# A change to a kernel

A Trainium2 kernel in raw Bass. Each change is traced through the code before it is run; then its result is given, and at the end why.

## The inputs

From the reference program:

~~~python
kernel_name = 'mk_recurrent_d1_jaxref_r8_0770d9'
_drawn_inputs = setup_inputs
def setup_inputs(seed: int=0):
    np.random.seed(seed)
    _w = jnp.asarray
    def _L0_attn_setup():
        import jax, jax.numpy as jnp
        import numpy as np
        K_FACTOR = 0.5
        key = jax.random.key(seed)
        k1, k2, k3, k4 = jax.random.split(key, 4)
        B, S, H, I = (1, 256, 512, 1376)
        x = jax.random.normal(k1, (B, S, H), dtype=jnp.float32)
        w_gate = jax.random.normal(k2, (I, H), dtype=jnp.float32) * 0.02
        w_up = jax.random.normal(k3, (I, H), dtype=jnp.float32) * 0.02
        w_down = jax.random.normal(k4, (H, I), dtype=jnp.float32) * 0.02
        return {'x': x, 'w_gate': w_gate, 'w_up': w_up, 'w_down': w_down}
    _L0_attn_in = _L0_attn_setup()
    def _L0_ffn_setup():
        import jax, jax.numpy as jnp
        import numpy as np
        DIM = 512
        INTER = 128
        E = 16
        GROUPS = 4
        LIM = 2
        K = 2
        SHARED_INTER = 2 * INTER
        SCALE = 1.0
        key = jax.random.key(seed)
        ks = jax.random.split(key, 16)
        def n(k, shape, s=0.02):
            return jax.random.normal(k, shape, jnp.float32) * s
        return {'x': jax.random.normal(ks[0], (1, 256, DIM), jnp.float32), 'router_w': n(ks[1], (DIM, E)), 'router_b': n(ks[2], (E,)), 'router_bias': n(ks[3], (E,), 1.0), 'ew1': n(ks[4], (E, DIM, INTER)), 'eb1': n(ks[5], (E, INTER)), 'ew2': n(ks[6], (E, DIM, INTER)), 'eb2': n(ks[7], (E, INTER)), 'ew3': n(ks[8], (E, INTER, DIM)), 'eb3': n(ks[9], (E, DIM)), 'sw1': n(ks[10], (DIM, SHARED_INTER)), 'sb1': n(ks[11], (SHARED_INTER,)), 'sw2': n(ks[12], (DIM, SHARED_INTER)), 'sb2': n(ks[13], (SHARED_INTER,)), 'sw3': n(ks[14], (SHARED_INTER, DIM)), 'sb3': n(ks[15], (DIM,))}
    _L0_ffn_in = _L0_ffn_setup()
    _d = {'L0_attn_x': _L0_attn_in['x'], 'L0_attn_w_gate': _L0_attn_in['w_gate'], 'L0_attn_w_up': _L0_attn_in['w_up'], 'L0_attn_w_down': _L0_attn_in['w_down'], 'L0_ffn_router_w': _L0_ffn_in['router_w'], 'L0_ffn_router_b': _L0_ffn_in['router_b'], 'L0_ffn_router_bias': _L0_ffn_in['router_bias'], 'L0_ffn_ew1': _L0_ffn_in['ew1'], 'L0_ffn_eb1': _L0_ffn_in['eb1'], 'L0_ffn_ew2': _L0_ffn_in['ew2'], 'L0_ffn_eb2': _L0_ffn_in['eb2'], 'L0_ffn_ew3': _L0_ffn_in['ew3'], 'L0_ffn_eb3': _L0_ffn_in['eb3'], 'L0_ffn_sw1': _L0_ffn_in['sw1'], 'L0_ffn_sb1': _L0_ffn_in['sb1'], 'L0_ffn_sw2': _L0_ffn_in['sw2'], 'L0_ffn_sb2': _L0_ffn_in['sb2'], 'L0_ffn_sw3': _L0_ffn_in['sw3'], 'L0_ffn_sb3': _L0_ffn_in['sb3']}
    _x0 = _d['L0_attn_x']
    _d['L0_attn_x'] = jax.random.normal(jax.random.fold_in(jax.random.key(seed), 1), (4, 256, 512), dtype=_x0.dtype)
    del _x0
    return _d
def setup_inputs(seed=0):
    import zlib
    import numpy as np
    out = dict(_drawn_inputs(seed))
    spreads = {}
    factors = {}
    for name, (base, spread) in spreads.items():
        noise = np.random.default_rng([zlib.crc32(name.encode()), seed]).standard_normal(out[name].shape)
        drawn = base * np.exp(spread * noise) if base else spread * noise
        out[name] = jnp.asarray(drawn.astype(out[name].dtype))
    for name, factor in factors.items():
        out[name] = (out[name] * factor).astype(out[name].dtype)
    return out
~~~

## The kernel

This version passes the check below. Parts that the changes do not touch are left out, as marked.

~~~python
from contextlib import ExitStack
import concourse.bass as bass
from concourse import mybir
F32 = mybir.dt.float32
F32R = mybir.dt.float32r
BF16 = mybir.dt.bfloat16
I32 = mybir.dt.int32
ALU = mybir.AluOpType
ACT = mybir.ActivationFunctionType
AX_X = mybir.AxisListType.X
P = 128
EPS = 1e-5
GROUPS, GROUP_LIMIT, TOP_K = 4, 2, 2
KEEP_FACTOR = 0.5
BIG = 3e38
BANK = 512
def gated_block_kernel(nc, x, w_gate_t, w_up_t, w_down_t, router_w, router_b, router_bias, expert_w12,
                       expert_w3b, expert_b3, shared_w12, shared_b12, shared_w3, shared_b3, out):
    T, H = x.shape
    I = w_gate_t.shape[1]
    E = router_w.shape[1]
    M = P
    SM = shared_w3.shape[0]
    NT = T // P
    HC = H // P
    IC = -(-I // P)
    I_LAST = I - (IC - 1) * P
    SC = SM // P
    N_DROP = int(KEEP_FACTOR * I)
    PER_GROUP = E // GROUPS
    FULL = T * TOP_K // P
    SLOT_TILES = FULL + E
    SLOTS = SLOT_TILES * P
    PAIRS, FULL_PAIRS = SLOT_TILES // 2, FULL // 2
    W12 = 2 * HC * M
    W3B = H + 2
    PIECES = [(a, min(a + BANK, I)) for a in range(0, I, BANK)]
    NP_ = len(PIECES)
# ... lines 39 to 46 stand in the diff
            return ctx.enter_context(nc.sbuf_tensor(name, shape, dt))
        def sem(name):
            return ctx.enter_context(nc.semaphore(name))
        bank = [ctx.enter_context(nc.psum_tensor(f"bank{i}", [P, BANK], F32)) for i in range(8)]
        xn_rows = nc.dram_tensor("xn_rows", [T, H], F32).ap()
        slot_token_dram = nc.dram_tensor("slot_token_dram", [SLOTS, 1], I32).ap()
        slot_y = nc.dram_tensor("slot_y", [SLOTS, H], F32).ap()
        def overlay(*layouts):
            made = []
            for layout in layouts[:-1]:
                with ExitStack() as phase:
                    made += [phase.enter_context(nc.sbuf_tensor(n, shape, dt)) for n, shape, dt in layout]
            return made + [sb(n, shape, dt) for n, shape, dt in layouts[-1]]
        W_SIZE = max(HC * I, IC * H)
        w_high = sb("w_high", [P, W_SIZE], F32R)
# ... lines 62 to 70 stand in the diff
        sb12 = sb("sb12", [P, 2 * SC])
        rw = sb("rw", [P, HC, E])
        rw_high = sb("rw_high", [P, HC, E], F32R)
# ... lines 74 to 87 stand in the diff
        xn = mag_rows[:, 0:NT * H].rearrange("p (t h) -> p t h", t=NT)
        shT = sb("shT", [P, SC, T])
        gateT = sb("gateT", [E + 1, T])
        ident = sb("ident", [P, P])
        before = sb("before", [P, P])
# ... lines 93 to 135 left out
        low = [sb(f"low{h}", [P, 2, HALF]) for h in range(2)]
        high = [sb(f"high{h}", [P, 2, HALF]) for h in range(2)]
        cur = [sb(f"cur{h}", [P, 2, HALF]) for h in range(2)]
        sums = [sb(f"sums{h}", [P, HALF]) for h in range(2)]
        signs = [sb(f"signs{h}", [P, HALF]) for h in range(2)]
        span = sb("span", [P, 2, HALF])
        step_a = sb("step_a", [P, HALF])
# ... lines 143 to 149 stand in the diff
        cnt = sb("cnt", [P, HALF])
        thr = sb("thr", [P, HALF], I32)
        cand = sb("cand", [P, HALF], I32)
        add = sb("add", [P, HALF], I32)
# ... lines 154 to 156 left out
        work = sb("work", [P, I])
        junk = work[:].bitcast(BF16)[:, 0:I]
        eq = work[:].bitcast(BF16)[:, I:2 * I]
        act_junk = sb("act_junk", [P, I], BF16)
        ties = act_junk[:].bitcast(mybir.dt.int16)
        sil = sb("sil", [P, 2, P])
        hT = sb("hT", [P, 2, P])
        y_sb = sb("y_sb", [P, 2, H])
# ... lines 165 to 167 left out
        names = """const_ready x_loaded0 x_loaded1 router_loaded gate_w_loaded0 gate_w_loaded1 gate_w_loaded2
            up_w_loaded0 up_w_loaded1 up_w_loaded2 shared_loaded down_w_loaded
            ln_var ln_root xn_ready xn_stored xnT_psum xnT_high_ready xnT_split w_high_ready w_split
            rw_high_ready rw_split sw12_high_ready sw12_split wd_high_ready wd_split
# ... lines 172 to 178 stand in the diff
            up_psum su_ready sdT_psum sdT_high_ready sdT_split down_psum z_psum yk_loaded0 yk_loaded1
            x_again0 x_again1 mix_ready g_ready o_ready out_stored0 out_stored1 dve_step""".split()
        S = {n: sem(n) for n in names}
        pair_of = lambda n: [S[n + "0"], S[n + "1"]]
# ... lines 183 to 185 left out
        thr_ready, act_counted = pair_of("thr_ready"), pair_of("act_counted")
        gate_w_loaded = [S[f"gate_w_loaded{c}"] for c in range(NP_)]
        up_w_loaded = [S[f"up_w_loaded{c}"] for c in range(NP_)]
        bad_ready, bad_summed, fall_step = pair_of("bad_ready"), pair_of("bad_summed"), pair_of("fall_step")
        GATE_UNITS = [(t, 0) for t in range(HALF)] + [(t, c) for t in range(HALF) for c in range(1, NP_)] + \
                     [(t, c) for t in range(HALF, NT) for c in range(NP_)]
        tile_done = lambda t: max(n for n, u in enumerate(GATE_UNITS) if u[0] == t) + 1
        xnT_bank = lambda t: bank[(3, 4, 6, 7)[t % 4]][:].rearrange("p (k m) -> p k m", k=HC)
        def extra(eng):
            eng.wait_ge(S["lists_ready"], 1)
            return eng.value_load(extra_pairs[0:1, 0:1], min_val=0, max_val=PAIRS - FULL_PAIRS)
        block = ctx.enter_context(nc.Block())
        @block.sync
        def _(sp):
# ... lines 200 to 214 left out
            sp.dma_start(sw12_raw[:], shared_w12.rearrange("(k p) n -> p k n", p=P)).then_inc(S["shared_loaded"], 16)
# ... lines 216 to 220 left out
            sp.dma_start(slot_y[FULL * P:SLOTS, :].rearrange("(j p) n -> p j n", p=P),
                         y_sb[:, 0:1, :].to_broadcast([P, SLOT_TILES - FULL, H])).then_inc(S["y_zeroed"], 16)
            def load_w12(j, b):
                e = sp.value_load(tile_expert[0:1, bass.ds(j, 1)], min_val=0, max_val=E - 1)
                sp.dma_start(w12[:, b, :], expert_w12[bass.ds(e * P, P), :]).then_inc(w12_loaded[b], 16)
                return e
            def load_w3b(e, b):
                sp.dma_start(w3b[:, b, :], expert_w3b[bass.ds(e * P, P), :]).then_inc(w3b_loaded[b], 16)
# ... lines 229 to 242 left out
            sp.wait_ge(S["gate_psum"], NT * NP_)
            for c, (a, b) in enumerate(PIECES):
                sp.dma_start(proj(w_raw)[:, :, a:b], w_up_t[:, a:b].rearrange("(k p) n -> p k n", p=P)
# ... lines 246 to 252 stand in the diff
            sp.dma_start(down(w_raw)[:, 0:IC - 1, :], w_down_t[0:(IC - 1) * P, :].rearrange("(k p) n -> p k n", p=P)
                         ).then_inc(S["down_w_loaded"], 16)
            sp.dma_start(down(w_raw)[0:I_LAST, IC - 1, :], w_down_t[(IC - 1) * P:I, :]).then_inc(S["down_w_loaded"], 16)
            with sp.Fori(1, FULL_PAIRS) as p:
                next_pair(p)
            with sp.Fori(0, PAIRS - FULL_PAIRS) as q:
                with sp.If(q < n_extra):
                    next_pair(q + FULL_PAIRS)
            last = n_extra * 2 + FULL
# ... lines 262 to 264 left out
            for b in range(2):
                sp.wait_ge(y_stored[b], (n_extra + FULL_PAIRS) * 16)
# ... lines 267 to 277 left out
        def _(pool):
# ... lines 279 to 287 left out
            pool.affine_select(out=ident[:], in_=ident[:], compare_op=ALU.not_equal, fill=1.0, base=0,
                               pattern=[[-1, P]], channel_multiplier=1).then_inc(S["const_ready"], 1)
            pool.affine_select(out=before[:], in_=ones[:], compare_op=ALU.is_gt, fill=0.0, base=0,
# ... lines 291 to 304 left out
            pool.wait_ge(S["shared_psum"], 4 * SC)
# ... lines 306 to 309 left out
                    out=xg[:, j % 2, :], out_offset=None, in_=xn_rows,
                    in_offset=bass.IndirectOffsetOnAxis(ap=slot_token[:, j:j + 1], axis=0)
                ).then_inc(xg_loaded[j % 2], 16)
# ... lines 313 to 323 stand in the diff
                    for b in range(2):
                        gather_tokens(FULL + 2 * q + b)
            pool.wait_ge(S["all_y_stored"], 1)
# ... lines 327 to 335 left out
        def _(act):
            unit = [0]
            def silu_gate():
# ... lines 339 to 343 left out
                if unit[0] == tile_done(HALF - 1):
                    act.wait_ge(S["w_split"], NP_)
                nc.scalar.activation(s[:, t, a:b], bank[unit[0] % NP_][:, 0:b - a], ACT.Silu).then_inc(S["s_ready"], 1)
                unit[0] += 1
                if t < HALF and c == NP_ - 1:
                    magnitude(0, t)
            def magnitude(h, i):
# ... lines 351 to 355 left out
                nc.scalar.activation(mag[:, i, :], s[:, t, :], ACT.Abs, accum_out=sums[h][:, i:i + 1]
                                     ).then_inc(S["mag_ready"], 1)
            def high_piece(src, c):
                a, b = PIECES[c]
# ... lines 360 to 379 stand in the diff
                                     ACT.Sqrt).then_inc(S["ln_root"], 1)
            def transposed_high(t):
                act.wait_ge(S["xnT_psum"], t + 1)
                nc.scalar.activation(xnT_high[:, :, t * P:(t + 1) * P], xnT_bank(t),
# ... lines 384 to 392 left out
            for c in range(1, NP_):
# ... lines 394 to 411 left out
            nc.scalar.activation(sw12_high[:], sw12_raw[:], ACT.Copy).then_inc(S["sw12_high_ready"], 1)
            for t in range(HALF, NT):
                for _ in range(NP_):
# ... lines 415 to 426 stand in the diff
                nc.scalar.activation(ssil[:, u % 2, :], bank[(3, 6)[u % 2]][:], ACT.Silu,
                                     bias=sb12[:, c:c + 1]).then_inc(S["ssil_ready"], 1)
# ... lines 429 to 439 stand in the diff
            def silu_h(j, b, loaded):
                act.wait_ge(w3b_loaded[b], loaded)
                act.wait_ge(S["h_psum"], j + 1)
                nc.scalar.activation(sil[:, b, :], bank[2 + b][:, 0:P], ACT.Silu,
                                     bias=w3b[:, b, H:H + 1]).then_inc(S["sil_ready"], 1)
            def copy_y(j, b, stored):
                act.wait_ge(S["y_psum"], j + 1)
# ... lines 447 to 474 stand in the diff
                    pair(q + FULL_PAIRS)
            def product_high(t):
                for q in range(3):
                    n = min(4, IC - 4 * q)
# ... lines 479 to 481 left out
                    nc.scalar.activation(sdT_high[:, t % 2, 4 * q * P:(4 * q + n) * P],
                                         bank[3 * (t % 2) + q][:, 0:n * P], ACT.Copy).then_inc(S["sdT_high_ready"], 1)
            act.wait_ge(S["s_masked"], NT)
            product_high(0)
            act.wait_ge(S["y_psum"], n_extra * 2 + FULL)
            act.wait_ge(y_stored[1], n_extra * 16 + (FULL_PAIRS - 1) * 16)
# ... lines 488 to 496 left out
        def _(dve):
            V = nc.vector
            steps = [0]
            def step(ins):
                steps[0] += 1
                ins.then_inc(S["dve_step"], 1)
                dve.wait_ge(S["dve_step"], steps[0])
            def link(ins, sem_, at):
                ins.then_inc(sem_, 1)
                dve.wait_ge(sem_, at)
            def low_piece(src, c, done):
                a, b = PIECES[c]
                dve.wait_ge(S["w_high_ready"], done)
                V.tensor_tensor(proj(w_low)[:, :, a:b], src[:, :, a:b], proj(w_high)[:, :, a:b].bitcast(F32),
                                ALU.subtract).then_inc(S["w_split"], 1)
            def transposed_low(t):
                dve.wait_ge(S["xnT_high_ready"], t + 1)
                V.tensor_tensor(xnT_low[:, :, t * P:(t + 1) * P], xnT_bank(t),
                                xnT_high[:, :, t * P:(t + 1) * P].bitcast(F32), ALU.subtract).then_inc(S["xnT_split"], 1)
            def normalise(b):
# ... lines 517 to 534 left out
                for t in range(b * HALF, (b + 1) * HALF):
                    V.tensor_scalar(xn[:, t, :], x_in[:, t, :], mv[:, t, 0:1], ln[:, 1, t:t + 1], ALU.subtract,
                                    ALU.mult).then_inc(S["xn_ready"], 1)
# ... lines 538 to 544 left out
            V.tensor_tensor(rw_low[:], rw[:], rw_high[:].bitcast(F32), ALU.subtract).then_inc(S["rw_split"], 1)
# ... lines 546 to 557 left out
            V.tensor_tensor(tmp_t[:], sc_t[:], over_e(red[:]), ALU.subtract).then_inc(S["exp_in"], 1)
# ... lines 559 to 584 left out
            for k in range(TOP_K):
                step(V.tensor_tensor(tmp_t[:], pick[k][:], sc_t[:], ALU.mult))
                step(V.tensor_reduce(val[k][:], tmp_t[:], AX_X, ALU.add))
            step(V.tensor_tensor(tmp_t[:], pick[0][:], over_e(val[0][:]), ALU.mult))
            step(V.tensor_tensor(msk_t, pick[1][:], over_e(val[1][:]), ALU.mult))
# ... lines 590 to 598 left out
            step(V.tensor_scalar(tiles_i[:], run_t[:], float(P - 1), None, ALU.add))
            step(V.tensor_scalar(tiles_i[:], tiles_i[:], P.bit_length() - 1, None, ALU.arith_shift_right))
            step(V.tensor_copy(tiles_f[:], tiles_i[:]))
            step(V.tensor_tensor_scan(tiles_end[:], zero1[:].to_broadcast([P, E]), tiles_f[:], 0.0, ALU.add, ALU.add))
            step(V.tensor_tensor(first_tile[:], tiles_end[:], tiles_f[:], ALU.subtract))
            step(V.tensor_scalar(run_t[:], first_tile[:], float(P), None, ALU.mult))
            step(V.tensor_tensor(pos_t, pos_t, over_t(run_t[:]), ALU.add))
            for k in range(TOP_K):
                step(V.tensor_tensor(tmp_t[:], pick[k][:], pos_t, ALU.mult))
                step(V.tensor_reduce(slot_f[:], tmp_t[:], AX_X, ALU.add))
# ... lines 609 to 611 left out
                step(V.tensor_scalar(slot_f[:], slot_f[:], float(SLOT_TILES), None, ALU.mult))
                step(V.scalar_tensor_tensor(list_at[k][:], slot_bf[:], float(1 - P * SLOT_TILES), slot_f[:],
                                            ALU.mult, ALU.add))
            step(V.tensor_scalar(extra_pairs[:], tiles_end[:, E - 1:E], float(1 - FULL), None, ALU.add))
            step(V.tensor_scalar(extra_pairs[:], extra_pairs[:], 1, None, ALU.arith_shift_right))
            step(V.tensor_tensor(te_cmp, first_tile[:, None, :].to_broadcast([P, SLOT_TILES, E]),
                                 iota_j[:, :, None].to_broadcast([P, SLOT_TILES, E]), ALU.is_le))
            step(V.tensor_reduce(te_f[:], te_cmp, AX_X, ALU.add))
# ... lines 620 to 625 left out
            V.tensor_tensor(sw12_low[:], sw12_raw[:], sw12_high[:].bitcast(F32), ALU.subtract).then_inc(S["sw12_split"], 1)
            def search_start(h):
                dve.wait_ge(S["mag_ready"], (h + 1) * HALF)
                step(V.memset(low[h][:], 0.0))
                step(V.memset(high[h][:], 0.9 * I))
                step(V.tensor_scalar(high[h][:, 0, :], sums[h][:], 2.001 / I, None, ALU.mult))
                V.tensor_scalar(cur[h][:, 0, :], sums[h][:], 0.79 / I, None, ALU.mult).then_inc(thr_ready[h], 1)
                dve.wait_ge(thr_ready[h], 1)
            def count(h, i, at=None):
                ins = V.tensor_scalar(junk, mag[:, i, :], cur[h][:, 0, i:i + 1], None, ALU.is_le, ALU.add,
                                      accum_out=cur[h][:, 1, i:i + 1])
                step(ins) if at is None else link(ins, S["dve_step"], at)
            def narrow(h, n_round, at=None):
                n = [0]
# ... lines 640 to 647 stand in the diff
                done(V.tensor_scalar(span[:], c, float(N_DROP), BIG, ALU.is_lt, ALU.mult))
                done(V.tensor_tensor(span[:], span[:], cur[h][:], ALU.max))
                done(V.tensor_tensor(high[h][:], high[h][:], span[:], ALU.min))
                done(V.tensor_tensor(span[:], high[h][:], low[h][:], ALU.subtract))
                done(V.tensor_scalar(step_a[:], span[:, 1, :], 1.0, None, ALU.add))
                done(V.reciprocal(step_a[:], step_a[:]))
                done(V.scalar_tensor_tensor(step_b[:], low[h][:, 1, :], -(N_DROP + 0.5 * WINDOW + 0.75), span[:, 0, :],
                                            ALU.add, ALU.mult))
                done(V.tensor_tensor(step_b[:], step_b[:], step_a[:], ALU.mult))
                V.tensor_tensor(cur[h][:, 0, :], low[h][:, 0, :], step_b[:], ALU.subtract).then_inc(thr_ready[h], 1)
                dve.wait_ge(thr_ready[h], n_round + 2)
            NARROW = 11
            def largest_counted(h, i):
                step(V.scalar_tensor_tensor(work[:], mag[:, i, :], low[h][:, 0, i:i + 1], mag[:, i, :], ALU.is_le, ALU.mult))
# ... lines 662 to 679 stand in the diff
                n_bad = dve.value_load(bad_i[h][0:1, 0:1], min_val=0, max_val=T)
                F = fall_step[h]
                with dve.If(n_bad > 0):
                    link(V.memset(bit_f[:], float(2 ** (BITS - 1))), F, 1)
                    link(V.memset(thr[:], 0), F, 2)
                    with dve.Fori(0, BITS) as bit:
                        at = bit * (HALF + 5) + 2
                        link(V.tensor_copy(bit_i[:], bit_f[:]), F, at + 1)
                        link(V.tensor_tensor(cand[:], thr[:], bit_i[:].to_broadcast([P, HALF]), ALU.bitwise_or), F, at + 2)
                        for i in range(HALF):
                            link(V.tensor_scalar(junk, mag[:, i, :], cand[:, i:i + 1].bitcast(F32), None, ALU.is_lt,
                                                 ALU.add, accum_out=cnt[:, i:i + 1]), F, at + 3 + i)
                        link(V.tensor_scalar(add[:], cnt[:], float(N_DROP), bit_f[:], ALU.is_lt, ALU.mult), F, at + HALF + 3)
                        link(V.tensor_tensor(thr[:], thr[:], add[:], ALU.bitwise_or), F, at + HALF + 4)
                        link(V.tensor_scalar(bit_f[:], bit_f[:], 0.5, None, ALU.mult), F, at + HALF + 5)
                    at = BITS * (HALF + 5) + 2
                    thr_f = thr[:].bitcast(F32)
                    for i in range(HALF):
                        link(V.tensor_scalar(junk, mag[:, i, :], thr_f[:, i:i + 1], None, ALU.is_lt, ALU.add,
                                             accum_out=cnt[:, i:i + 1]), F, at + 1 + i)
                    at += HALF + 1
                    link(V.tensor_scalar(need[:], cnt[:], -1.0, float(N_DROP), ALU.mult, ALU.add), F, at)
                    for i in range(HALF):
                        th = thr_f[:, i:i + 1]
# ... lines 704 to 716 stand in the diff
                c, half = u // 2, u % 2
                dve.wait_ge(S["ssil_ready"], u + 1)
                dve.wait_ge(S["shared_psum"], 2 * u + 2)
                V.scalar_tensor_tensor(shT[:, c, half * BANK:(half + 1) * BANK], bank[(4, 7)[u % 2]][:],
                                       sb12[:, SC + c:SC + c + 1], ssil[:, u % 2, :],
                                       ALU.add, ALU.mult).then_inc(S["shT_ready"], 1)
            def multiply_up(t):
                if t >= HALF:
                    dve.wait_ge(S["mag_ready"], t + 1)
                for c, (a, b) in enumerate(PIECES):
                    dve.wait_ge(S["up_psum"], t * NP_ + c + 1)
                    V.tensor_tensor(s[:, t, a:b], s[:, t, a:b], bank[3 * (t % 2) + c][:, 0:b - a],
                                    ALU.mult).then_inc(S["su_ready"], 1)
            search_start(0)
            for n in range(ROUNDS):
                search_round(0, n)
                if n >= 2:
                    mul_shared(n - 2)
                    if n >= 3:
# ... lines 736 to 796 stand in the diff
                        mul_h(q * 2 + (FULL + b), b)
            def product_low(t):
                for q in range(3):
                    n = min(4, IC - 4 * q)
                    dve.wait_ge(S["sdT_high_ready"], 3 * t + q + 1)
                    cols = slice(4 * q * P, (4 * q + n) * P)
                    V.tensor_tensor(sdT_low[:, t % 2, cols], bank[3 * (t % 2) + q][:, 0:n * P],
                                    sdT_high[:, t % 2, cols].bitcast(F32), ALU.subtract).then_inc(S["sdT_split"], 1)
            def mix_experts(t):
# ... lines 806 to 810 left out
                step(V.scalar_tensor_tensor(mix, yk[0][:, b, :], val[0][:, t:t + 1], bank[7][:], ALU.mult, ALU.add))
                V.scalar_tensor_tensor(mix, yk[1][:, b, :], val[1][:, t:t + 1], mix, ALU.mult,
                                       ALU.add).then_inc(S["mix_ready"], 1)
            def finish(t):
# ... lines 815 to 819 left out
                step(V.tensor_tensor(o_sb[:, b, :], g, bank[6][:], ALU.mult))
# ... lines 821 to 829 left out
        def _(pe):
            TE = nc.tensor
            pe.wait_ge(S["const_ready"], 9)
            def product3(dst, stat_high, stat_low, mov_high, mov_low, first, last):
                TE.matmul(dst, stat_high, mov_high, start=first, stop=False)
                TE.matmul(dst, stat_high, mov_low, start=False, stop=False)
                return TE.matmul(dst, stat_low, mov_high, start=False, stop=last)
            def transpose_rows(t):
# ... lines 838 to 840 left out
                for k in range(HC):
                    ins = TE.transpose(xnT_bank(t)[:, k, :], xn[:, t, k * P:(k + 1) * P], ident[:])
                ins.then_inc(S["xnT_psum"], 1)
            def project(t, c, dst):
                a, b = PIECES[c]
                for k in range(HC):
                    rows = slice(t * P, (t + 1) * P)
                    ins = product3(dst[:, 0:b - a], xnT_high[:, k, rows], xnT_low[:, k, rows],
# ... lines 849 to 852 left out
            for n, (t, c) in enumerate(GATE_UNITS):
# ... lines 854 to 859 left out
                if n >= NP_:
                    pe.wait_ge(S["s_ready"], n - NP_ + 1)
                project(t, c, bank[n % NP_]).then_inc(S["gate_psum"], 1)
# ... lines 863 to 887 left out
            for u in range(2 * SC):
                c, half = u // 2, u % 2
                for m in range(2):
# ... lines 891 to 893 left out
                    for k in range(HC):
                        rows, cols = slice(c * P, (c + 1) * P), slice(half * BANK, (half + 1) * BANK)
                        ins = product3(dst[:], sw12_high[:, m * HC + k, rows], sw12_low[:, m * HC + k, rows],
                                       xnT_high[:, k, cols], xnT_low[:, k, cols], k == 0, k == HC - 1)
                    ins.then_inc(S["shared_psum"], 1)
            for t in range(NT):
                for c in range(NP_):
                    if t == 0:
                        pe.wait_ge(S["w_split"], NP_ + c + 1)
                        if c == 0:
                            pe.wait_ge(S["s_ready"], NT * NP_)
                    elif t == 1:
                        pe.wait_ge(S["shT_ready"], 2 * SC)
                    else:
                        pe.wait_ge(S["su_ready"], (t - 2) * NP_ + c + 1)
# ... lines 909 to 914 left out
            def project_h(j, b, loaded):
                pe.wait_ge(S["xgT_ready"], j + 1)
                pe.wait_ge(w12_loaded[b], loaded)
                for m in range(2):
                    for k in range(HC):
                        ins = TE.matmul(bank[2 + b][:, m * P:(m + 1) * P], w12[:, b, (m * HC + k) * M:(m * HC + k + 1) * M],
                                        xgT[:, b, k * P:(k + 1) * P], start=(k == 0), stop=(k == HC - 1))
                ins.then_inc(S["h_psum"], 1)
            def project_y(j, b, emptied):
                pe.wait_ge(S["hT_ready"], j + 1)
                if emptied is not None:
                    pe.wait_ge(S["y_ready"], emptied)
                TE.matmul(bank[4 + b][:], hT[:, b, :], w3b[:, b, 0:H], start=True,
                          stop=True).then_inc(S["y_psum"], 1)
            def pair(p, first=False):
                for b in range(2):
                    transpose_xg(p * 2 + b, b, p * 16 + 16)
                if not first:
                    project_y(p * 2 - 1, 1, None if isinstance(p, int) and p == 1 else p * 2 - 2)
                for b in range(2):
                    project_h(p * 2 + b, b, p * 16 + 16)
                project_y(p * 2, 0, None if first else p * 2 - 1)
            n_extra = extra(pe)
            pe.wait_ge(S["su_ready"], NT * NP_)
            pair(0, first=True)
            pair(1)
            with pe.Fori(2, FULL_PAIRS) as p:
                pair(p)
            with pe.Fori(0, PAIRS - FULL_PAIRS) as q:
                with pe.If(q < n_extra):
                    pair(q + FULL_PAIRS)
            def transpose_products(t):
                for q in range(3):
                    if t >= 2:
                        pe.wait_ge(S["sdT_split"], 3 * (t - 2) + q + 1)
                    for k in range(4 * q, min(4 * q + 4, IC)):
# ... lines 951 to 953 left out
            pe.wait_ge(S["s_masked"], NT)
            pe.wait_ge(S["hT_ready"], n_extra * 2 + (FULL - 1))
            transpose_products(0)
            pe.wait_ge(S["hT_ready"], n_extra * 2 + FULL)
            pe.wait_ge(S["y_ready"], n_extra * 2 + (FULL - 2))
            TE.matmul(bank[5][:], hT[:, 1, :], w3b[:, 1, 0:H], start=True, stop=True).then_inc(S["y_psum"], 1)
            for t in range(NT):
# ... lines 961 to 964 left out
                for k in range(SC):
                    TE.matmul(bank[7][:], shT[:, k, t * P:(t + 1) * P], sw3[:, k, :], start=(k == 0), stop=False)
                TE.matmul(bank[7][:], gateT[:, t * P:(t + 1) * P], b3_all[:], start=False, stop=True).then_inc(S["z_psum"], 1)
                if t == 0:
# ... lines 969 to 975 stand in the diff
                    a, b = CHUNKS[k]
                    if k % 4 == 0:
                        pe.wait_ge(S["sdT_split"], 3 * t + k // 4 + 1)
                    cols = slice(k * P, (k + 1) * P)
                    ins = product3(bank[6][:], sdT_high[0:b - a, t % 2, cols], sdT_low[0:b - a, t % 2, cols],
                                   down(w_high)[0:b - a, k, :], down(w_low)[0:b - a, k, :], k == 0, k == IC - 1)
                ins.then_inc(S["down_psum"], 1)
def kernel(L0_attn_x, L0_attn_w_gate, L0_attn_w_up, L0_attn_w_down, L0_ffn_router_w, L0_ffn_router_b,
# ... lines 984 to 989 left out
    B, S_, H = x.shape
    ew1, ew2, ew3 = (np.asarray(w) for w in (L0_ffn_ew1, L0_ffn_ew2, L0_ffn_ew3))
    E, _, M = ew1.shape
    def by_partition(w):
        return w.reshape(E, H // P, P, M).transpose(0, 2, 1, 3).reshape(E * P, H // P * M)
    eb = [np.asarray(b).reshape(E * M, 1) for b in (L0_ffn_eb1, L0_ffn_eb2)]
    expert_w12 = np.concatenate([by_partition(ew1), by_partition(ew2)], axis=1)
    expert_w3b = np.concatenate([ew3.reshape(E * M, H), *eb], axis=1)
    sb1, sb2 = (np.asarray(b).reshape(-1, P).T for b in (L0_ffn_sb1, L0_ffn_sb2))
    arrays = {
        "x": x.reshape(B * S_, H),
# ... lines 1001 to 1012 left out
        "shared_b3": np.asarray(L0_ffn_sb3).reshape(1, H),
# ... lines 1014 to 1017 left out
    out = nc.dram_tensor("out", (B * S_, H), F32, kind="ExternalOutput").ap()
    gated_block_kernel(nc, *args, out)
    r = run_bass_kernel_spmd(nc, [arrays], core_ids=[0])
    return r.results[0]["out"].reshape(B, S_, H)
~~~

## The check

Each version is built for the chip and then run in the instruction-level simulator with its race detector on. The run must end, and the outputs must be finite and agree with the reference within bounds. A version can fail by a data race, a semaphore race, a deadlock, NaN or inf, wrong values, a read of memory that it has not written, or a refusal by the build. The simulator fills memory that was never written with NaN and refuses most reads of bytes that still belong to an earlier tile.

## Change 1, to the kernel above

~~~diff
--- before.py
+++ after.py
@@ -39,8 +39,11 @@
     HALF = NT // 2
     BITS = 31
     ROUNDS = 6
+    BY_DVE = (1, 2)
+    UP_ROUNDS = 3
     WINDOW = 7
     CHUNKS = [(k * P, min((k + 1) * P, I)) for k in range(IC)]
+    assert (ROUNDS - UP_ROUNDS) * 2 + 2 * HALF + 2 == FULL and BY_DVE[1] == 2
     assert HC == HALF and H == BANK and FULL % 2 == 0 and E % 2 == 0 and T == 8 * P and I % 2 == 0
     with ExitStack() as ctx:
         def sb(name, shape, dt=F32):
@@ -62,9 +65,8 @@
         w_raw, w_low = overlay([("w_raw", [P, W_SIZE], F32)], [("w_low", [P, W_SIZE], F32R)])
         proj = lambda w: w[:, 0:HC * I].rearrange("p (k n) -> p k n", k=HC)
         down = lambda w: w[:, 0:IC * H].rearrange("p (k n) -> p k n", k=IC)
-        sw12_raw, sw12_low, mask0, w12, w3b = overlay(
-            [("sw12_raw", [P, 2 * HC, SM], F32)], [("sw12_low", [P, 2 * HC, SM], F32R)],
-            [("mask0", [P, HALF, I], BF16)], [("w12", [P, 2, W12], F32), ("w3b", [P, 2, W3B], F32)])
+        sw12_raw, sw12_low, w12 = overlay([("sw12_raw", [P, 2 * HC, SM], F32)], [("sw12_low", [P, 2 * HC, SM], F32R)],
+                                          [("w12", [P, 2, W12], F32)])
         sw12_high, xg, xgT = overlay([("sw12_high", [P, 2 * HC, SM], F32R)],
                                      [("xg", [P, 2, H], F32), ("xgT", [P, 2, H], F32)])
         sw3 = sb("sw3", [P, SC, H])
@@ -74,14 +76,15 @@
         rw_low = sb("rw_low", [P, HC, E], F32R)
         b3_all = sb("b3_all", [E + 1, H])
         rb_all = sb("rb_all", [P, 2, E])
-        mask1, sdT_high, mix_g, xnT_high = overlay(
-            [("mask1", [P, HALF, I], BF16)], [("sdT_high", [P, 2, IC * P], F32R), ("mix_g", [P, 2, H], F32)],
+        sdT_high, mix_g, xnT_high = overlay(
+            [("sdT_high", [P, 2, IC * P], F32R), ("mix_g", [P, 2, H], F32)],
             [("xnT_high", [P, HC, T], F32R)])
         sdT_low, x_end, xnT_low = overlay([("sdT_low", [P, 2, IC * P], F32R), ("x_end", [P, 2, H], F32)],
                                           [("xnT_low", [P, HC, T], F32R)])
         mix, g = mix_g[:, 0, :], mix_g[:, 1, :]
         s = sb("s", [P, NT, I])
         wg_raw = s[:, NT - HC:NT, :]
+        w3b = sb("w3b", [P, 2, W3B])
         x_in = s[:].rearrange("p t n -> p (t n)")[:, 0:NT * H].rearrange("p (t h) -> p t h", t=NT)
         mag_rows = sb("mag_rows", [P, HALF * I])
         mag = mag_rows[:].rearrange("p (t n) -> p t n", t=HALF)
@@ -143,7 +146,8 @@
         step_b = sb("step_b", [P, HALF])
         top8 = sb("top8", [P, HALF, 8])
         hit8 = sb("hit8", [P, HALF, 8])
-        kept = sb("kept", [P, HALF])
+        cut = [sb(f"cut{h}", [P, HALF]) for h in range(2)]
+        above = sb("above", [P, HALF])
         bad = sb("bad", [P, 1])
         bad_all = sb("bad_all", [P, 1])
         bad_i = [sb(f"bad_i{h}", [P, 1], I32) for h in range(2)]
@@ -172,7 +176,7 @@
             logitsT_psum logitsT_ready logits_ready exp_in exp_out picks_ready
             rank_ready gates_ready gateT_psum gateT_ready lists_ready list_zeroed list_scattered list_loaded
             gate_psum s_ready mag_ready thr_ready0 thr_ready1 act_counted0 act_counted1 bad_ready0 bad_ready1
-            bad_summed0 bad_summed1 fall_step0 fall_step1 searched s_masked
+            bad_summed0 bad_summed1 fall_step0 fall_step1 s_masked
             shared_psum ssil_ready shT_ready
             w12_loaded0 w12_loaded1 w3b_loaded0 w3b_loaded1 xg_loaded0 xg_loaded1 xgT_psum xgT_ready
             h_psum sil_ready hT_ready y_psum y_ready y_stored0 y_stored1 all_y_stored y_zero y_zeroed
@@ -246,7 +250,6 @@
                              ).then_inc(up_w_loaded[c], 16)
             n_extra = extra(sp)
             sp.wait_ge(S["shared_psum"], 4 * SC)
-            sp.wait_ge(S["s_masked"], HALF)
             for b in range(2):
                 load_w3b(load_w12(b, b), b)
             sp.wait_ge(S["up_psum"], NT * NP_)
@@ -313,11 +316,20 @@
             def sum_bad(h):
                 pool.wait_ge(bad_ready[h], 1)
                 pool.partition_all_reduce(bad_all[:], bad[:], P, bass.bass_isa.ReduceOp.add).then_inc(bad_summed[h], 1)
+            def low_down(k):
+                if k == 0:
+                    pool.wait_ge(S["wd_high_ready"], 2)
+                rows = slice(0, P if k < IC - 1 else I_LAST)
+                pool.tensor_tensor(down(w_low)[rows, k, :], down(w_raw)[rows, k, :], down(w_high)[rows, k, :].bitcast(F32),
+                                   ALU.subtract).then_inc(S["wd_split"], 1)
             for j in range(FULL):
                 gather_tokens(j)
                 if j == 1:
                     sum_bad(0)
-                if j == 7:
+                if 7 <= j < 13:
+                    for k in range((j - 7) * 2, min((j - 6) * 2, IC)):
+                        low_down(k)
+                if j == 12:
                     sum_bad(1)
             for q in range(PAIRS - FULL_PAIRS):
                 with pool.If(n_extra > q):
@@ -360,20 +372,14 @@
                 nc.scalar.activation(proj(w_high)[:, :, a:b], src[:, :, a:b], ACT.Copy).then_inc(S["w_high_ready"], 1)
             def count_tile(h, i, n_round):
                 act.wait_ge(thr_ready[h], n_round + 1)
-                act.wait_ge(act_counted[h], (n_round * 2) + i - HALF // 2)
+                before_it = n_round * (HALF - BY_DVE[h]) + i - BY_DVE[h]
+                if before_it > 0:
+                    act.wait_ge(act_counted[h], before_it)
                 nc.scalar.activation(act_junk[:], mag[:, i, :], ACT.Sign, bias=cur[h][:, 0, i:i + 1], scale=-1.0,
                                      accum_out=signs[h][:, i:i + 1]).then_inc(act_counted[h], 1)
-            def count_first(h):
-                act.wait_ge(thr_ready[h], 1)
-                nc.scalar.activation(act_junk[:], mag[:, 2, :], ACT.Sign, bias=cur[h][:, 0, 2:3], scale=-1.0,
-                                     accum_out=signs[h][:, 2:3]).then_inc(act_counted[h], 1)
-                count_tile(h, 3, 0)
-            def count_both(h, n_round):
-                if n_round == 0:
-                    count_first(h)
-                else:
-                    for i in (2, 3):
-                        count_tile(h, i, n_round)
+            def count_tiles(h, n_round):
+                for i in range(BY_DVE[h], HALF):
+                    count_tile(h, i, n_round)
             def ln_root(b):
                 act.wait_ge(S["ln_var"], b + 1)
                 nc.scalar.activation(ln[:, 1, b * HALF:(b + 1) * HALF], ln[:, 0, b * HALF:(b + 1) * HALF],
@@ -415,12 +421,12 @@
                     silu_gate()
                 n = t - HALF - 1
                 if n >= 0:
-                    count_both(0, n)
+                    count_tiles(0, n)
             act.wait_ge(S["y_zeroed"], 16)
             for u in range(2 * SC):
                 c = u // 2
                 if HALF - 1 + u < ROUNDS:
-                    count_both(0, HALF - 1 + u)
+                    count_tiles(0, HALF - 1 + u)
                 act.wait_ge(S["shared_psum"], 2 * u + 1)
                 if u >= 2:
                     act.wait_ge(S["shT_ready"], u - 1)
@@ -429,11 +435,11 @@
                 if u >= 1:
                     act.wait_ge(up_w_loaded[u - 1], 16)
                     high_piece(proj(w_raw), u - 1)
-            act.wait_ge(S["searched"], 1)
             for i in range(HALF):
+                act.wait_ge(S["s_masked"], i + 1)
                 magnitude(1, i)
-            for n in range(ROUNDS):
-                count_both(1, n)
+            for n in range(UP_ROUNDS):
+                count_tiles(1, n)
             def copy_xgT(j, b):
                 act.wait_ge(S["xgT_psum"], j + 1)
                 nc.scalar.activation(xgT[:, b, :], bank[b][:], ACT.Copy).then_inc(S["xgT_ready"], 1)
@@ -447,28 +453,26 @@
                 if stored is not None:
                     act.wait_ge(y_stored[b], stored)
                 nc.scalar.activation(y_sb[:, b, :], bank[4 + b][:], ACT.Copy).then_inc(S["y_ready"], 1)
-            def pair(p):
+            def pair(p, n_round=None):
+                first, second = (isinstance(p, int) and p == n for n in range(2))
                 for b in range(2):
                     copy_xgT(p * 2 + b, b)
-                copy_y(p * 2 - 1, 1, p * 16 - 16)
+                if not first:
+                    copy_y(p * 2 - 1, 1, None if second else p * 16 - 16)
                 for b in range(2):
+                    if n_round is not None:
+                        count_tile(1, BY_DVE[1] + b, n_round)
                     silu_h(p * 2 + b, b, p * 16 + 16)
-                copy_y(p * 2, 0, p * 16)
+                copy_y(p * 2, 0, None if first else p * 16)
             n_extra = extra(act)
-            for p in range(2):
-                for b in range(2):
-                    copy_xgT(p * 2 + b, b)
-                if p == 1:
-                    copy_y(1, 1, None)
-                for b in range(2):
-                    silu_h(p * 2 + b, b, p * 16 + 16)
-                copy_y(p * 2, 0, 16 * p or None)
+            for p in range(ROUNDS - UP_ROUNDS):
+                pair(p, UP_ROUNDS + p)
             act.wait_ge(S["down_w_loaded"], 32)
             nc.scalar.activation(down(w_high)[:, 0:IC - 1, :], down(w_raw)[:, 0:IC - 1, :], ACT.Copy
                                  ).then_inc(S["wd_high_ready"], 1)
             nc.scalar.activation(down(w_high)[0:I_LAST, IC - 1, :], down(w_raw)[0:I_LAST, IC - 1, :], ACT.Copy
                                  ).then_inc(S["wd_high_ready"], 1)
-            with act.Fori(2, FULL_PAIRS) as p:
+            with act.Fori(ROUNDS - UP_ROUNDS, FULL_PAIRS) as p:
                 pair(p)
             with act.Fori(0, PAIRS - FULL_PAIRS) as q:
                 with act.If(q < n_extra):
@@ -640,8 +644,9 @@
                 def done(ins):
                     n[0] += 1
                     step(ins) if at is None else link(ins, S["dve_step"], at + n[0])
-                dve.wait_ge(act_counted[h], n_round * 2 + 2)
-                done(V.tensor_scalar(cur[h][:, 1, 2:4], signs[h][:, 2:4], 0.5, 0.5 * I, ALU.mult, ALU.add))
+                dve.wait_ge(act_counted[h], (n_round + 1) * (HALF - BY_DVE[h]))
+                by_act = slice(BY_DVE[h], HALF)
+                done(V.tensor_scalar(cur[h][:, 1, by_act], signs[h][:, by_act], 0.5, 0.5 * I, ALU.mult, ALU.add))
                 c = cur[h][:, 1:2, :].to_broadcast([P, 2, HALF])
                 done(V.scalar_tensor_tensor(span[:], c, float(N_DROP + WINDOW), cur[h][:], ALU.is_le, ALU.mult))
                 done(V.tensor_tensor(low[h][:], low[h][:], span[:], ALU.max))
@@ -662,18 +667,21 @@
                 step(V.max(top8[:, i, :], work[:]))
             def exact_threshold(h):
                 step(V.tensor_scalar(step_a[:], low[h][:, 1, :], -float(N_DROP), None, ALU.add))
+                step(V.tensor_tensor(hit8[:], top8[:], low[h][:, 0, :, None].to_broadcast([P, HALF, 8]), ALU.is_equal))
+                step(V.tensor_reduce(above[:], hit8[:], AX_X, ALU.add))
+                by_act = slice(BY_DVE[h], HALF)
+                step(V.scalar_tensor_tensor(step_a[:, by_act], above[:, by_act], 0.5, step_a[:, by_act], ALU.mult, ALU.add))
                 step(V.tensor_tensor(hit8[:], iota_j[:, None, 0:8].to_broadcast([P, HALF, 8]),
                                      step_a[:, :, None].to_broadcast([P, HALF, 8]), ALU.subtract))
-                step(V.scalar_tensor_tensor(top8[:], hit8[:], 0.0, top8[:], ALU.is_ge, ALU.mult))
-                step(V.scalar_tensor_tensor(hit8[:], hit8[:], 1.0, top8[:], ALU.is_lt, ALU.mult))
-                step(V.tensor_reduce(step_b[:], hit8[:], AX_X, ALU.add))
-            keep = [mask0, mask1]
-            def mask(h, i):
-                step(V.tensor_scalar(keep[h][:, i, :], mag[:, i, :], step_b[:, i:i + 1], None, ALU.is_gt, ALU.add,
-                                     accum_out=kept[:, i:i + 1]))
-            def check_counts(h):
-                step(V.tensor_scalar(step_a[:], kept[:], float(I - N_DROP), None, ALU.not_equal))
-                V.tensor_reduce(bad[:], step_a[:], AX_X, ALU.add).then_inc(bad_ready[h], 1)
+                step(V.scalar_tensor_tensor(hit8[:], hit8[:], 0.0, top8[:], ALU.is_ge, ALU.mult))
+                step(V.tensor_reduce(cut[h][:], hit8[:], AX_X, ALU.max))
+            def check_cut(h):
+                step(V.tensor_tensor(hit8[:], top8[:], cut[h][:, :, None].to_broadcast([P, HALF, 8]), ALU.is_gt))
+                step(V.tensor_reduce(above[:], hit8[:], AX_X, ALU.add))
+                step(V.tensor_tensor(above[:], above[:], step_a[:], ALU.is_equal))
+                step(V.scalar_tensor_tensor(above[:], step_a[:], 0.0, above[:], ALU.is_ge, ALU.mult))
+                step(V.tensor_scalar(above[:], above[:], -1.0, 1.0, ALU.mult, ALU.add))
+                V.tensor_reduce(bad[:], above[:], AX_X, ALU.add).then_inc(bad_ready[h], 1)
             def general_search(h):
                 dve.wait_ge(bad_summed[h], 1)
                 step(V.tensor_copy(bad_i[h][:], bad_all[:]))
@@ -704,13 +712,15 @@
                         link(V.tensor_scalar(eq, mag[:, i, :], th, None, ALU.is_equal), F, at + 1)
                         link(V.tensor_tensor_scan(ties, zero1[:].to_broadcast([P, I]), eq, 0.0, ALU.add, ALU.add), F, at + 2)
                         link(V.scalar_tensor_tensor(eq, ties, need[:, i:i + 1], eq, ALU.is_gt, ALU.mult), F, at + 3)
-                        link(V.scalar_tensor_tensor(keep[h][:, i, :], mag[:, i, :], th, eq, ALU.is_gt, ALU.add), F, at + 4)
+                        link(V.scalar_tensor_tensor(mag[:, i, :], mag[:, i, :], th, eq, ALU.is_gt, ALU.add), F, at + 4)
                         at += 4
+                    link(V.memset(cut[h][:], 0.5), F, at + 1)
             def apply_mask(h, i):
                 t = h * HALF + i
-                V.tensor_tensor(s[:, t, :], s[:, t, :], keep[h][:, i, :], ALU.mult).then_inc(S["s_masked"], 1)
+                V.scalar_tensor_tensor(s[:, t, :], mag[:, i, :], cut[h][:, i:i + 1], s[:, t, :], ALU.is_gt,
+                                       ALU.mult).then_inc(S["s_masked"], 1)
             def search_round(h, n):
-                for i in range(2):
+                for i in range(BY_DVE[h]):
                     count(h, i)
                 narrow(h, n)
             def mul_shared(u):
@@ -736,61 +746,46 @@
                         low_piece(proj(w_raw), n - 3, NP_ + n - 2)
             for i in range(HALF):
                 largest_counted(0, i)
+                if i >= 2:
+                    multiply_up(i - 2)
             exact_threshold(0)
-            dve.wait_ge(S["shared_psum"], 4 * SC)
-            for i in range(HALF):
-                mask(0, i)
-            check_counts(0)
-            for t in range(2):
-                dve.wait_ge(S["mag_ready"], HALF)
-                multiply_up(t)
+            check_cut(0)
+            dve.wait_ge(S["su_ready"], 2 * NP_)
             general_search(0)
-            V.memset(add[:], 0).then_inc(S["searched"], 1)
-            for t in range(2, HALF):
-                multiply_up(t)
-            dve.wait_ge(S["su_ready"], HALF * NP_)
-            for i in range(HALF):
+            for i in range(2):
                 apply_mask(0, i)
+            for i in range(2, HALF):
+                multiply_up(i)
+                dve.wait_ge(S["su_ready"], (i + 1) * NP_)
+                apply_mask(0, i)
+            multiply_up(HALF)
             search_start(1)
-            for t in range(HALF, NT):
-                multiply_up(t)
-                if t - HALF < ROUNDS:
-                    search_round(1, t - HALF)
+            for n in range(UP_ROUNDS):
+                search_round(1, n)
+                multiply_up(HALF + 1 + n)
             def mul_h(j, b):
                 dve.wait_ge(S["sil_ready"], j + 1)
                 V.scalar_tensor_tensor(hT[:, b, :], bank[2 + b][:, P:2 * P], w3b[:, b, H + 1:H + 2],
                                        sil[:, b, :], ALU.add, ALU.mult).then_inc(S["hT_ready"], 1)
             n_extra = extra(dve)
-            def low_down(rows, chunks):
-                V.tensor_tensor(down(w_low)[rows, chunks, :], down(w_raw)[rows, chunks, :],
-                                down(w_high)[rows, chunks, :].bitcast(F32), ALU.subtract).then_inc(S["wd_split"], 1)
-            for n in range(ROUNDS - HALF):
-                search_round(1, HALF + n)
-            j = 0
+            for n in range(UP_ROUNDS, ROUNDS):
+                j = (n - UP_ROUNDS) * 2
+                for i in range(BY_DVE[1]):
+                    count(1, i)
+                    mul_h(j + i, i)
+                narrow(1, n)
+            j = (ROUNDS - UP_ROUNDS) * 2
             for i in range(HALF):
-                mul_h(j, j % 2)
                 largest_counted(1, i)
-                j += 1
+                mul_h(j + i, (j + i) % 2)
             exact_threshold(1)
-            for i in range(0, HALF, 2):
-                mul_h(j, j % 2)
-                mask(1, i)
-                mask(1, i + 1)
-                j += 1
-            check_counts(1)
-            dve.wait_ge(S["wd_high_ready"], 2)
-            for rows, chunks in ((slice(0, P), slice(0, 4)), (slice(0, P), slice(4, 8)), (slice(0, P), slice(8, IC - 1)),
-                                 (slice(0, I_LAST), slice(IC - 1, IC))):
-                mul_h(j, j % 2)
-                low_down(rows, chunks)
-                j += 1
+            mul_h(j + HALF, (j + HALF) % 2)
+            check_cut(1)
+            mul_h(j + HALF + 1, (j + HALF + 1) % 2)
             general_search(1)
             for i in range(HALF):
-                mul_h(j, j % 2)
                 apply_mask(1, i)
-                j += 1
-            for j in range(j, FULL):
-                mul_h(j, j % 2)
+                mul_h(j + HALF + 2 + i, (j + HALF + 2 + i) % 2)
             with dve.Fori(0, PAIRS - FULL_PAIRS) as q:
                 with dve.If(q < n_extra):
                     for b in range(2):
@@ -969,7 +964,7 @@
                     pe.wait_ge(S["y_ready"], n_extra * 2 + FULL)
                     transpose_products(1)
                 if t == 0:
-                    pe.wait_ge(S["wd_split"], 4)
+                    pe.wait_ge(S["wd_split"], IC)
                 else:
                     pe.wait_ge(S["o_ready"], t)
                 for k in range(IC):
~~~

### Trace

1. The diff, hunk by hunk.
   - Constants `BY_DVE = (1, 2)` and `UP_ROUNDS = 3`, plus an assert.
   - `mask0` leaves the `sw12_raw`/`w12` overlay, and `w3b` becomes its own tensor.
   - `mask1` leaves the `xnT_high` overlay.
   - `kept` becomes `cut[2]` and `above`; semaphore `searched` goes.
   - SP drops `s_masked >= HALF` before the first `w12`/`w3b` loads.
   - Pool takes `low_down`, 11 chunks for j = 7..12, and `sum_bad(1)` moves to j = 12.
   - ACT: new `count_tile` waits, `magnitude(1, i)` waits on `s_masked`, and `pair(p, n_round)` carries counts.
   - DVE: `narrow`, `exact_threshold`, `check_cut`, the fallback writing into `mag`, `apply_mask` and a new schedule.
   - PE waits `wd_split >= IC`.

2. Constants: NT=8, HALF=4, IC=11, I_LAST=96, FULL=16, NP_=3, N_DROP=688. The assert gives 3*2 + 8 + 2 = 16 = FULL, and `BY_DVE[1] == 2` holds.

3. Do the overlays still cover their phases? `w12` is 2*1024*4 = 8192 B and `sw12_raw` is 8*256*4 = 8192 B, so the retained last layout covers the earlier ones. `sdT_high` plus `mix_g` is 11264 + 4096 = 15360 B, under `xnT_high` at 16384 B. `w3b` moves 4112 B out of a 12304 B overlay, leaving that sum unchanged; `cut` and `above` add a few tens of bytes. Space growth is small.

4. Is the removed SP wait needed? It protected `mask0`, which is gone. `w12` now covers only `sw12_raw`/`sw12_low`, whose last reader is PE; `sp.wait_ge(S["shared_psum"], 4 * SC)` orders that. `w3b` has no predecessor in its bytes.

5. ACT counting, half 0: tiles 1, 2, 3. Round 0 has `before_it` 0, 1, 2; round 5 has 15, 16, 17. DVE waits `(n_round + 1) * 3`, that is 3 up to 18. Half 1 has two tiles per round: 0, 1 up to 10, 11, with DVE waits 2 up to 12. Could the first half-1 count overwrite `act_junk` unordered? It waits `thr_ready[1]`, which DVE raises after `narrow(0, 5)` saw 18 counts and after any fallback use of `ties`. Columns `by_act` of `signs` are exactly those ACT writes.

6. DVE half 0. `multiply_up(0)` and `(1)` now run inside the `largest_counted` loop. They overwrite `s` tiles that magnitudes read, and the explicit `mag_ready` wait is gone; `search_start(0)` already waited `mag_ready >= 4`. PE's up product needs `w_split` 4..6 and, for t=1, `shT_ready` 4, both finished by round n=5. `dve.wait_ge(S["su_ready"], 2 * NP_)` precedes masking of tiles 0 and 1; tiles 2 and 3 wait 9 and 12. These same-engine reads are fenced.

7. Can ACT overwrite `mag` early? `magnitude(1, i)` waits `s_masked >= i + 1`, and `apply_mask(0, i)` is the last reader of that tile and carries the increment. The whole-half fallback comes before. `multiply_up(4)` waits `mag_ready >= 5`, reachable after mask 0; `search_start(1)` waits 8. No cycle there.

8. Up schedule, half 1: `multiply_up` runs 4, then 5, 6, 7 after rounds 0, 1, 2. PE's t=6 needs `su_ready` 13..15, given by t=4; t=7 needs 16..18, given by t=5. `su_ready` reaches 24 and PE starts `pair(0)`.

9. The interleaved rounds. In `pair(0, 3)` ACT copies both xgT buffers, counts tile 2 (`thr_ready[1] >= 4`, raised by `narrow(1, 2)`), does `silu_h(0)`, counts tile 3, then `silu_h(1)`. DVE counts 0, does `mul_h(0)`, counts 1, does `mul_h(1)`, then `narrow(1, 3)` waits 8. ACT reaches 8 before `silu_h(1)`. `copy_y(0)` needs `hT_ready` 1. For p=1, `copy_y(1, 1, None)` needs `y_psum` 2, met by `hT_ready` 2; counts need `thr_ready` 5, from `narrow(1, 3)`. For p=2, the stored values are 16 and 32, as p*16-16 and p*16. The run closes with `mul_h` 0..5 done, and ACT's Fori starts at 3.

10. Remaining `mul_h`: 6..9 with `largest_counted`, 10, 11, then `general_search(1)`, then 12..15. That totals 16. Pool reaches `sum_bad(1)` after gather 12. Its buffer is freed by the transpose of token 10, in pair 5, whose predecessor pair 4 needs only `mul_h` through 8. `bad_ready[1]` needs `mul_h(10)`, hence tokens 10 and 11, already gathered. The printed dependencies leave no loop; the wait line inside `gather_tokens` is left out.

11. Pool `low_down`: j=7 gives k 0,1; j=9 gives 4,5; j=12 gives only 10, since 12 is cut to IC. Eleven increments meet `wd_split >= 11`. At k=0 Pool waits `wd_high_ready >= 2`. ACT raises that after pair 2, tokens 0..5, all gathered before j=7. The write over `w_raw` in place follows ACT's read; the DMA is ordered through `down_w_loaded >= 32`, and PE's old `w_low` readers ended at `up_psum` 24. Rows 0:96 for k=10 match PE's slice. All operands are SBUF, which Pool may touch.

12. Threshold arithmetic. ACT's sum gives less + 0.5*equal; `above` counts top8 values equal to `low`, and 0.5*above turns it into a count of <=. DVE tile columns already count <=. With count 691, step_a = 3; indices >= 3 survive and the max is top8[3], the 688th smallest. `mag > cut` keeps 688. `check_cut` finds 3 above it, equal to step_a, so not bad. With `low` still 0, step_a = -688 and the `is_ge` factor marks it bad. A tie just above the cut gives above < step_a, also bad. A step_a of 8 would need an exact tie pair at `low`, negligible for this data.

13. Fallback: `mag` becomes 0 or 1 and `cut` is set to 0.5 under linked waits at+1..at+4, then at+1. `apply_mask` then keeps ones.

14. Does `apply_mask(1, 3)` see `multiply_up(7)` finished? PE waits `su_ready >= 24` before `h_psum`, ACT follows, and DVE waits `sil_ready`. `step_a` survives `mul_h(10)`, which writes only `hT`. `bad` is rewritten for half 1 after DVE waited `bad_summed[0]`.

15. Forecast. No certain fault is found. The riskiest new access is ACT's half-1 write of `mag[:, i, :]` after DVE's masking read, closed by `act.wait_ge(S["s_masked"], i + 1)`; next is Pool's in-place write of `w_low`, closed by `pool.wait_ge(S["wd_high_ready"], 2)`. The residual risk lies in Pool's fp32r output at the build, on which the Trainium skill does not say, and in the left-out gather wait. A pass is expected.

Verdict before the run: it passes the check (chance of passing: 82 in 100).

### Result

The version passed the check.

## Why change 1 passed

A near version deadlocked:

~~~text
DeadlockException: Deadlock detected!
simulate(): machine quiescent with 17 timeline(s) still parked — deadlock:
  Core 0: PL waits for ACT, ACT waits for PE, PE waits for PL.
  The program has branches, so an instruction said to be still to come may never run.
  Core 0: PL is stuck at I-463 (TensorTensor, kernel.py:323): wd_high_ready (Sem125) is 0 and must be >= 2. ACT I-939 (Activation, kernel.py:472) would add 1, but comes 13 instructions after I-919, where ACT is stuck; 1 more instruction would add to it.
  Core 0: ACT is stuck at I-919 (Activati
~~~

From that version to this one:

~~~diff
--- before.py
+++ after.py
@@ -327,9 +327,8 @@
                 if j == 1:
                     sum_bad(0)
-                if 4 <= j < 12:
-                    low_down(j - 4)
-                if j == 11:
-                    for k in range(8, IC):
+                if 7 <= j < 13:
+                    for k in range((j - 7) * 2, min((j - 6) * 2, IC)):
                         low_down(k)
+                if j == 12:
                     sum_bad(1)
             for q in range(PAIRS - FULL_PAIRS):
~~~

The tight place is Pool's blocking wait in the middle of its gathers. `low_down(0)` runs `pool.wait_ge(S["wd_high_ready"], 2)`. ACT makes those increments only after `for p in range(ROUNDS - UP_ROUNDS)`, which is pairs 0 to 2, or tokens 0 to 5. PE transposes both tokens of a pair before the rest of that pair, so ACT needs tokens up to 5 gathered first.

`if 7 <= j < 13:` follows `gather_tokens(j)`. When Pool first waits, it has issued gathers 0 to 7, so pair 2 can finish and ACT can raise the semaphore to 2.

The near version entered at `if 4 <= j < 12:`. Pool had issued only gathers 0 to 4. The message shows Pool stuck with `wd_high_ready` at 0, ACT waiting for PE and PE waiting for Pool; the item PE lacked is likely token 5, since the message is cut before naming it.

The rest of the schedule agrees. The eleven `wd_split` increments meet `pe.wait_ge(S["wd_split"], IC)`. `sum_bad(1)` at `j == 12` needs `mul_h(10)`, whose pair uses tokens 10 and 11, already gathered. The deciding rule is program order on each queue plus the semaphore counts, and it comes from the code and the message.

On a chip. No chip run of this version is shown, and a pass in the simulator leaves that open.

The trace in hindsight. The forecast was right, and step 11 decided it: `wd_high_ready` follows tokens 0..5, "all gathered before j=7". Step 10 did the same for `sum_bad(1)`.

Step 12 has one false number: "With `low` still 0, step_a = -688". That holds for DVE's columns. In the `by_act` columns all eight `top8` zeros equal `low`, so `above` is 8 and step_a is -688 + 4 = -684. It stays negative, so the row is still marked bad.

The pass settles, for this check, step 15's doubt on Pool's fp32r output and the left-out gather wait on which step 10 rested. The exact tie pair that step 12 called negligible stays open: step_a 8 would give cut 0 with above 8, unmarked (not run).

To carry over. When work with a blocking wait is moved into a queue that also issues gathers, count which gathers the awaited increment needs and check that they are all issued before the first such wait.
